# A change to a kernel

A Trainium2 kernel in raw Bass. Each change is traced through the code before it is run; then its result is given, and at the end why.

## The inputs

The reference program's inputs, by name, type and shape:

~~~text
x: float32 [2, 1024, 256]
itok_B_0_63: int32 [2]
itok_B_0_2: int32 [2]
L0_cond_W: float32 [64, 256, 256]
L0_cond_b: float32 [64, 256]
L1_cond_wi: float32 [5, 256, 1024]
L1_cond_wo: float32 [5, 1024, 256]
L1_cond_swi: float32 [2, 256, 1024]
L1_cond_swo: float32 [2, 1024, 256]
L1_cond_g1: float32 [768, 256]
L1_cond_g2: float32 [256, 3]
~~~

## The kernel

This version passes the check below.

~~~python
from contextlib import ExitStack
import concourse.bass as bass
from concourse import mybir
P = 128
F32 = mybir.dt.float32
F32R = mybir.dt.float32r
I32 = mybir.dt.int32
ALU = mybir.AluOpType
ACT = mybir.ActivationFunctionType
AX = mybir.AxisListType
TOK = 512
DC = 2
SHARED = 2
GROUPS = 4
DIRECT = 2
WARMUP = 16
SLOTS = 3
RAW_A21, RAW_S = 896, 1024
RAW = RAW_S + 4 * P
WO, A11, A12, A22, S1, S2, S3, S4 = 0, 512, 640, 768, 896, 1024, 1152, 1280
A21 = S1
SPLIT = S4 + P
PLAIN = A22 + P
PAIRS = [((0, 0), (0, 1)), ((1, 1), (1, 0)), ((0, 0), (1, 0)), ((1, 1), (0, 1))]
PASSES = [(0, 0), (0, 1), (1, 2), (2, 2), (1, 3), (2, 3)]
KEPT = 4
N = len(PASSES) * GROUPS
PAD = 40
PARTS = [(0, 0, 0), (0, 0, 1), (0, 1, 1), (1, 1, 0), (1, 1, 1), (1, 0, 1)]
ORDER = [0, 2, 1, 3]
NTH = [1, 3, 2, 4]
def build(nc, x_t, cat_w, cat_b, mlp_w, mlp_ids, cat_ids, g1, g2, out_t):
    B, _, _, S = x_t.shape
    D = DC * P
    HALVES = S // TOK
    CATS = cat_w.shape[0]
    BANKS = mlp_w.shape[0]
    EXPERTS = BANKS - SHARED
    assert B == 2 and HALVES == 2
    with ExitStack() as ctx:
        def sb(name, shape, dt=F32, within=ctx):
            return within.enter_context(nc.sbuf_tensor(name, shape, dt))
        def psum(name):
            return ctx.enter_context(nc.psum_tensor(name, [P, TOK], F32))
        def sem(name):
            return ctx.enter_context(nc.semaphore(name))
        x1 = sb("x1", [P, B, HALVES, DC, TOK])
        part_hi = sb("part_hi", [P, len(PARTS), TOK], F32R)
        part_lo = sb("part_lo", [P, len(PARTS), TOK], F32R)
        t_raw = sb("t_raw", [P, 4, TOK])
        t_hi = sb("t_hi", [P, 2, 4, TOK], F32R)
        t_lo = sb("t_lo", [P, 2, 4, TOK], F32R)
        staged = sb("staged", [P, 2, RAW])
        m_hi = sb("m_hi", [P, SLOTS, SPLIT], F32R)
        m_lo = sb("m_lo", [P, SLOTS, SPLIT], F32R)
        with ExitStack() as early:
            w_raw = sb("w_raw", [P, B, DC * D], F32, early)
            w_hi = sb("w_hi", [P, B, DC * D], F32R, early)
            w_lo = sb("w_lo", [P, B, DC * D], F32R, early)
        kept = sb("kept", [P, 3, TOK])
        g1_sb = sb("g1_sb", [P, 3 * DC, D])
        g2_sb = sb("g2_sb", [P, DC, 3])
        bias = sb("bias", [P, B, DC])
        ones = sb("ones", [P, P])
        gate_part = sb("gate_part", [P, B, D])
        gate_h = sb("gate_h", [P, B * DC])
        logit_half = sb("logit_half", [P, B, 3])
        logit_part = sb("logit_part", [P, B, 3])
        neg_max = sb("neg_max", [P, B])
        exps = sb("exps", [P, B, 3])
        exp_sum = sb("exp_sum", [P, B])
        inv_sum = sb("inv_sum", [P, B])
        mix = sb("mix", [P, B, 3])
        table = sb("table", [P, 1])
        sb("fill", [P, PAD])
        h_hi = sb("h_hi", [P, 2, 4, TOK], F32R)
        h_lo = sb("h_lo", [P, 2, 4, TOK], F32R)
        with ExitStack() as early:
            x_hi = sb("x_hi", [P, B, HALVES, DC, TOK], F32R, early)
            x_lo = sb("x_lo", [P, B, HALVES, DC, TOK], F32R, early)
        y = sb("y", [P, KEPT, 2, DC * TOK])
        acc = [[psum(f"acc{s}{d}") for d in range(DC)] for s in range(2)]
        chain = psum("chain")
        left = psum("left")
        right = psum("right")
        corner = psum("corner")
        hidden = [left, chain, corner, right]
        x_loaded = [[[sem(f"x_loaded{b}{t}{d}") for d in range(DC)] for t in range(HALVES)] for b in range(B)]
        w_loaded = [[sem(f"w_loaded{b}{d}") for d in range(DC)] for b in range(B)]
        bias_loaded = [sem(f"bias_loaded{b}") for b in range(B)]
        staged_loaded = [sem(f"staged_loaded{i}") for i in range(2)]
        wo_loaded = [sem(f"wo_loaded{i}") for i in range(DIRECT)]
        g_loaded = sem("g_loaded")
        ones_ready = sem("ones_ready")
        x_hi_ready = [sem(f"x_hi_ready{b}") for b in range(B)]
        x_first_hi = sem("x_first_hi")
        x_split = [[sem(f"x_split{b}{t}") for t in range(HALVES)] for b in range(B)]
        w_hi_ready = sem("w_hi_ready")
        w_split = [sem(f"w_split{b}") for b in range(B)]
        layer0_done = sem("layer0_done")
        x1_ready = sem("x1_ready")
        part_hi_ready = sem("part_hi_ready")
        part_split = sem("part_split")
        b12_hi_ready = sem("b12_hi_ready")
        b12_split = sem("b12_split")
        t_ready = sem("t_ready")
        t_hi_ready = sem("t_hi_ready")
        t_split = sem("t_split")
        sums_ready = sem("sums_ready")
        m_hi_ready = sem("m_hi_ready")
        m_split = sem("m_split")
        direct_done = sem("direct_done")
        chain_done = sem("chain_done")
        left_done = sem("left_done")
        right_done = sem("right_done")
        kept_ready = sem("kept_ready")
        hidden_ready = sem("hidden_ready")
        h_hi_ready = sem("h_hi_ready")
        h_split = sem("h_split")
        outputs_done = sem("outputs_done")
        y_first = sem("y_first")
        y_second = sem("y_second")
        gate_sums = sem("gate_sums")
        gate_hidden_done = sem("gate_hidden_done")
        gate_steps = sem("gate_steps")
        logits_done = sem("logits_done")
        neg_max_ready = sem("neg_max_ready")
        exps_ready = sem("exps_ready")
        inv_ready = sem("inv_ready")
        mix_ready = sem("mix_ready")
        added = [[sem(f"added{b}{t}") for t in range(HALVES)] for b in range(B)]
        last_added = sem("last_added")
        out_written = sem("out_written")
        def x1_part(b, t, d):
            return x1[:, b, t, d, :]
        def x1_tile(b, t):
            return x1[:, b, t, :, :].rearrange("p d n -> p (d n)")
        def x_part(tensor, b, t, d):
            return tensor[:, b, t, d, :]
        def y_part(q, side, d):
            return y[:, q, side, d * TOK:(d + 1) * TOK]
        def part_no(tile, d):
            return PARTS.index((*tile, d))
        def load_x(eng, b, t):
            for d in range(DC):
                eng.dma_start(x1_part(b, t, d), x_t[b][:, d, t * TOK:(t + 1) * TOK]).then_inc(x_loaded[b][t][d], 16)
        def group_weights(bank, j, columns):
            return mlp_w[bank, j % GROUPS:j % GROUPS + 1, :, columns].rearrange("a k p n -> p (a k n)")
        def load_group(eng, bank, j):
            if j < DIRECT:
                eng.dma_start(staged[:, j % 2, A11:RAW_S], group_weights(bank, j, slice(A11, RAW_S))).then_inc(staged_loaded[j % 2], 16)
                eng.dma_start(staged[:, j % 2, WO:A11], group_weights(bank, j, slice(WO, A11))).then_inc(wo_loaded[j], 16)
            else:
                eng.dma_start(staged[:, j % 2, 0:RAW_S], group_weights(bank, j, slice(0, RAW_S))).then_inc(staged_loaded[j % 2], 16)
        def nth(j, i):
            return i + 1 if j < DIRECT else NTH[i]
        def first_part(j):
            return j + 1 if j < DIRECT else 2 * j + 1
        def second_part(j):
            return DIRECT + j + 1 if j < DIRECT else 2 * j + 2
        def before(j, each):
            return (j - DIRECT) * each
        def tile_used(j, i):
            return 8 * j + DC * (i + 1)
        def acc_done(q, side, d):
            return 8 * (q * GROUPS + GROUPS - 1) + 4 * side + DC + d + 1
        block = ctx.enter_context(nc.Block())
        @block.sync
        def _(sp):
            def load_layer0(b):
                cat = sp.value_load(cat_ids[0:1, b:b + 1], min_val=0, max_val=CATS - 1)
                for d in range(DC):
                    sp.dma_start(w_raw[:, b, d * D:(d + 1) * D], cat_w[bass.ds(cat, 1), :, d].rearrange("a p n -> p (a n)")
                                 ).then_inc(w_loaded[b][d], 16)
                sp.dma_start(bias[:, b, :], cat_b[bass.ds(cat, 1)].rearrange("a p d -> p (a d)")).then_inc(bias_loaded[b], 16)
            load_layer0(0)
            for q, (kind, _) in enumerate(PASSES):
                if kind == 0:
                    mlp = sp.value_load(mlp_ids[0:1, q:q + 1], min_val=0, max_val=EXPERTS - 1)
                    bank = bass.ds(mlp, 1)
                else:
                    bank = slice(EXPERTS + kind - 1, EXPERTS + kind)
                for j in range(q * GROUPS, (q + 1) * GROUPS):
                    if j >= 2:
                        sp.wait_ge(m_split, second_part(j - 2))
                    load_group(sp, bank, j)
                    if j == 1:
                        for t in range(HALVES):
                            load_x(sp, 1, t)
                        load_layer0(1)
                if q == 0:
                    sp.wait_ge(layer0_done, B * HALVES * DC)
                    sp.dma_start(g1_sb[:], g1).then_inc(g_loaded, 16)
                    sp.dma_start(g2_sb[:], g2).then_inc(g_loaded, 16)
            for b in range(B):
                sp.wait_ge(added[b][0], 3)
                sp.dma_start(out_t[b, :, :, 0:TOK], x1[:, b, 0, :, :]).then_inc(out_written, 16)
            for n, (b, t) in enumerate(PAIRS[PASSES[-1][1]]):
                for d in range(DC):
                    sp.wait_ge(last_added, n * DC + d + 1)
                    sp.dma_start(out_t[b, :, d, t * TOK:(t + 1) * TOK], x1_part(b, t, d)).then_inc(out_written, 16)
            sp.wait_ge(out_written, 16 * (B + 2 * DC))
        @block.gpsimd
        def _(pool):
            def subtract(out, a, b):
                return nc.gpsimd.tensor_tensor(out, a, b, ALU.subtract)
            def split_first(j, second):
                at, to = (WO, A11) if second else (A11, RAW_S)
                pool.wait_ge(m_hi_ready, second_part(j) if second else first_part(j))
                subtract(m_lo[:, j % SLOTS, at:to], staged[:, j % 2, at:to], m_hi[:, j % SLOTS, at:to].bitcast(F32)).then_inc(m_split, 1)
            def split_group(j):
                raw = staged[:, j % 2, :]
                pool.wait_ge(staged_loaded[j % 2], 16 * (j // 2 + 1))
                a11, a12, a22, a21 = (raw[:, at:at + P] for at in (A11, A12, A22, RAW_A21))
                s1, s2, s3, s4 = (raw[:, RAW_S + i * P:RAW_S + (i + 1) * P] for i in range(4))
                n = before(j, 4)
                nc.gpsimd.tensor_tensor(s1, a21, a22, ALU.add).then_inc(sums_ready, 1)
                subtract(s3, a11, a21).then_inc(sums_ready, 1)
                pool.wait_ge(sums_ready, n + 1)
                subtract(s2, s1, a11).then_inc(sums_ready, 1)
                pool.wait_ge(sums_ready, n + 3)
                subtract(s4, a12, s2).then_inc(sums_ready, 1)
                pool.wait_ge(m_hi_ready, first_part(j))
                subtract(m_lo[:, j % SLOTS, 0:PLAIN], raw[:, 0:PLAIN], m_hi[:, j % SLOTS, 0:PLAIN].bitcast(F32)).then_inc(m_split, 1)
                pool.wait_ge(m_hi_ready, second_part(j))
                subtract(m_lo[:, j % SLOTS, S1:SPLIT], raw[:, RAW_S:RAW], m_hi[:, j % SLOTS, S1:SPLIT].bitcast(F32)).then_inc(m_split, 1)
            def pair_sums(pair):
                (b, t), (c, u) = PAIRS[pair]
                t1, t2, t3, t4 = (t_raw[:, i, :] for i in range(4))
                if pair:
                    pool.wait_ge(t_split, 4 * pair)
                subtract(t1, x1_part(c, u, 0), x1_part(b, t, 0)).then_inc(t_ready, 1)
                pool.wait_ge(t_ready, 4 * pair + 1)
                subtract(t2, x1_part(c, u, 1), t1).then_inc(t_ready, 1)
                subtract(t3, x1_part(c, u, 1), x1_part(c, u, 0)).then_inc(t_ready, 1)
                pool.wait_ge(t_ready, 4 * pair + 2)
                subtract(t4, x1_part(b, t, 1), t2).then_inc(t_ready, 1)
            def split_sums(pair):
                for i in range(4):
                    pool.wait_ge(t_hi_ready, 4 * pair + i + 1)
                    subtract(t_lo[:, pair % 2, i, :], t_raw[:, i, :], t_hi[:, pair % 2, i, :].bitcast(F32)).then_inc(t_split, 1)
            split_first(0, False)
            split_first(1, False)
            for d in range(DC):
                pool.wait_ge(x_hi_ready[1], d + 1)
                subtract(x_part(x_lo, 1, 0, d), x1_part(1, 0, d), x_part(x_hi, 1, 0, d).bitcast(F32)).then_inc(x_split[1][0], 1)
            split_first(0, True)
            split_first(1, True)
            pool.wait_ge(x1_ready, 4)
            pair_sums(0)
            for j in range(DIRECT, N):
                split_group(j)
                if j in (3, 5, 9):
                    pair = (3, 5, 9).index(j) + 1
                    pool.wait_ge(x1_ready, 8)
                    pair_sums(pair)
                if j in (4, 7, 11):
                    split_sums((4, 7, 11).index(j) + 1)
        @block.scalar
        def _(act):
            def split_first_hi(j, second):
                at, to = (WO, A11) if second else (A11, RAW_S)
                if second:
                    act.wait_ge(wo_loaded[j], 16)
                else:
                    act.wait_ge(staged_loaded[j % 2], 16)
                nc.scalar.copy(m_hi[:, j % SLOTS, at:to], staged[:, j % 2, at:to]).then_inc(m_hi_ready, 1)
            def split_hi(j):
                if j >= SLOTS:
                    act.wait_ge(outputs_done, tile_used(j - SLOTS, 3))
                act.wait_ge(staged_loaded[j % 2], 16 * (j // 2 + 1))
                nc.scalar.copy(m_hi[:, j % SLOTS, 0:PLAIN], staged[:, j % 2, 0:PLAIN]).then_inc(m_hi_ready, 1)
            def split_hi_sums(j):
                act.wait_ge(sums_ready, before(j + 1, 4))
                nc.scalar.copy(m_hi[:, j % SLOTS, S1:SPLIT], staged[:, j % 2, RAW_S:RAW]).then_inc(m_hi_ready, 1)
            def x_hi_of(b, t, d):
                act.wait_ge(x_loaded[b][t][d], 16)
                nc.scalar.copy(x_part(x_hi, b, t, d), x1_part(b, t, d)).then_inc(x_hi_ready[b], 1)
            def w_hi_of(b, d):
                act.wait_ge(w_loaded[b][d], 16)
                nc.scalar.copy(w_hi[:, b, d * D:(d + 1) * D], w_raw[:, b, d * D:(d + 1) * D]).then_inc(w_hi_ready, 1)
            def part_hi_of(n):
                b, t, d = PARTS[n]
                act.wait_ge(x1_ready, b * 4 + t * DC + d + 1)
                nc.scalar.copy(part_hi[:, n, :], x1_part(b, t, d)).then_inc(part_hi_ready, 1)
            def keep(j, n):
                act.wait_ge(chain_done, before(j, 4) + n + 1)
                if j > DIRECT:
                    act.wait_ge(hidden_ready, before(j, 3))
                nc.scalar.copy(kept[:, n, :], chain[:]).then_inc(kept_ready, 1)
            def hidden_hi(j, i):
                if j >= 2:
                    act.wait_ge(outputs_done, tile_used(j - 2, i))
                if j < DIRECT:
                    act.wait_ge(direct_done, 4 * j + i + 1)
                elif i == 1:
                    act.wait_ge(chain_done, before(j, 4) + 4)
                else:
                    act.wait_ge(hidden_ready, before(j, 3) + {0: 1, 2: 2, 3: 3}[i])
                nc.scalar.activation(h_hi[:, j % 2, i, :], hidden[i][:], ACT.Relu).then_inc(h_hi_ready, 1)
            def t_hi_of(pair, i):
                if pair >= 2:
                    act.wait_ge(right_done, before((pair - 1) * GROUPS, 2))
                act.wait_ge(t_ready, 4 * pair + i + 1)
                nc.scalar.copy(t_hi[:, pair % 2, i, :], t_raw[:, i, :]).then_inc(t_hi_ready, 1)
            load_x(act, 0, 0)
            act.wait_ge(ones_ready, 1)
            nc.scalar.activation(table[:], ones[:, 0:1], ACT.Relu)
            load_x(act, 0, 1)
            for d in range(DC):
                w_hi_of(0, d)
            for d in range(DC):
                x_hi_of(0, 1, d)
            split_first_hi(0, False)
            part_hi_of(0)
            part_hi_of(1)
            act.wait_ge(x1_ready, 3)
            nc.scalar.copy(t_hi[:, 1, 0, :], x1_part(0, 1, 0)).then_inc(b12_hi_ready, 1)
            part_hi_of(2)
            split_first_hi(1, False)
            hidden_hi(0, 0)
            x_hi_of(1, 0, 0)
            hidden_hi(0, 1)
            x_hi_of(1, 0, 1)
            hidden_hi(0, 2)
            split_first_hi(0, True)
            hidden_hi(0, 3)
            for d in range(DC):
                w_hi_of(1, d)
            split_first_hi(1, True)
            for d in range(DC):
                x_hi_of(1, 1, d)
            for i in range(4):
                hidden_hi(1, i)
            for n in range(4):
                t_hi_of(0, n)
            split_hi(DIRECT)
            split_hi_sums(DIRECT)
            for j in range(DIRECT, N):
                keep(j, 0)
                if j + 1 < N:
                    split_hi(j + 1)
                keep(j, 1)
                hidden_hi(j, 0)
                if j + 1 < N:
                    split_hi_sums(j + 1)
                keep(j, 2)
                hidden_hi(j, 2)
                hidden_hi(j, 1)
                hidden_hi(j, 3)
                q = j // GROUPS - 1
                if j % GROUPS == 0 and 0 <= q < KEPT:
                    for d in range(DC):
                        act.wait_ge(outputs_done, acc_done(q, 0, d))
                        nc.scalar.copy(y_part(q, 0, d), acc[0][d][:]).then_inc(y_first, 1)
                if j == 2:
                    for n in range(3, 6):
                        part_hi_of(n)
                for pair, first in ((1, 2), (2, 5), (3, 9)):
                    if j in (first, first + 1):
                        for n in range((j - first) * 2, (j - first) * 2 + 2):
                            t_hi_of(pair, n)
                if j == 4 * GROUPS + 3:
                    act.wait_ge(logits_done, 1)
                    act.wait_ge(neg_max_ready, 1)
                    for b in range(B):
                        nc.scalar.activation(exps[:, b, :], left[:, 8 + b * 3:11 + b * 3], ACT.Exp, bias=neg_max[:, b:b + 1],
                                             accum_out=exp_sum[:, b:b + 1]).then_inc(exps_ready, 1)
        @block.vector
        def _(dve):
            def subtract(out, a, b):
                return nc.vector.tensor_tensor(out, a, b, ALU.subtract)
            def make_x1(b, t, d):
                dve.wait_ge(layer0_done, b * 4 + t * DC + d + 1)
                nc.vector.scalar_tensor_tensor(out=x1_part(b, t, d), in0=acc[t][d][:], scalar=bias[:, b, d:d + 1],
                                               in1=x1_part(b, t, d), op0=ALU.add, op1=ALU.add).then_inc(x1_ready, 1)
            def part_lo_of(n):
                dve.wait_ge(part_hi_ready, n + 1)
                subtract(part_lo[:, n, :], x1_part(*PARTS[n]), part_hi[:, n, :].bitcast(F32)).then_inc(part_split, 1)
            def hidden_lo(j, i):
                dve.wait_ge(h_hi_ready, 4 * j + nth(j, i))
                nc.vector.scalar_tensor_tensor(out=h_lo[:, j % 2, i, :], in0=hidden[i][:], scalar=0.0,
                                               in1=h_hi[:, j % 2, i, :].bitcast(F32), op0=ALU.max, op1=ALU.subtract
                                               ).then_inc(h_split, 1)
            def add_kept(out, product, n):
                nc.vector.tensor_tensor(out[:], product[:], kept[:, n, :], ALU.add).then_inc(hidden_ready, 1)
            def gate_partial(q):
                kind, pair = PASSES[q]
                for side, (b, t) in enumerate(PAIRS[pair]):
                    if t:
                        continue
                    for d in range(DC):
                        row = g1_sb[:, kind * DC + d, :]
                        first_token = y[:, q, side, d * TOK:d * TOK + 1]
                        if side == 0:
                            dve.wait_ge(y_first, q * DC + d + 1)
                        else:
                            dve.wait_ge(y_second, q * DC + d + 1)
                        if kind == 0 and d == 0:
                            dve.wait_ge(g_loaded, 32)
                            nc.vector.tensor_scalar(gate_part[:, b, :], row, first_token, None, ALU.mult).then_inc(gate_sums, 1)
                        else:
                            dve.wait_ge(gate_sums, gate_count[0])
                            nc.vector.scalar_tensor_tensor(out=gate_part[:, b, :], in0=row, scalar=first_token,
                                                           in1=gate_part[:, b, :], op0=ALU.mult, op1=ALU.add
                                                           ).then_inc(gate_sums, 1)
                        gate_count[0] += 1
            gate_count = [0]
            def gate_logits():
                dve.wait_ge(gate_hidden_done, 1)
                nc.vector.tensor_scalar(gate_h[:], left[:, 0:B * DC], 0.0, None, ALU.max).then_inc(gate_steps, 1)
                dve.wait_ge(gate_steps, 1)
                for b in range(B):
                    nc.vector.tensor_scalar(logit_half[:, b, :], g2_sb[:, 0, :], gate_h[:, b * DC:b * DC + 1], None,
                                            ALU.mult).then_inc(gate_steps, 1)
                for b in range(B):
                    dve.wait_ge(gate_steps, b + 2)
                    nc.vector.scalar_tensor_tensor(out=logit_part[:, b, :], in0=g2_sb[:, 1, :],
                                                   scalar=gate_h[:, b * DC + 1:b * DC + 2], in1=logit_half[:, b, :],
                                                   op0=ALU.mult, op1=ALU.add).then_inc(gate_steps, 1)
            def gate_max():
                dve.wait_ge(logits_done, 1)
                nc.vector.tensor_reduce(neg_max[:], left[:, 8:8 + B * 3].rearrange("p (b k) -> p b k", b=B), AX.X, ALU.max,
                                        negate=True).then_inc(neg_max_ready, 1)
            def gate_softmax():
                dve.wait_ge(exps_ready, B)
                nc.vector.reciprocal(inv_sum[:], exp_sum[:]).then_inc(inv_ready, 1)
                dve.wait_ge(inv_ready, 1)
                for b in range(B):
                    nc.vector.tensor_scalar(mix[:, b, :], exps[:, b, :], inv_sum[:, b:b + 1], None, ALU.mult).then_inc(mix_ready, 1)
                dve.wait_ge(mix_ready, B)
            def add_tile(q, side):
                kind, pair = PASSES[q]
                b, t = PAIRS[pair][side]
                if kind and t == 0:
                    dve.wait_ge(added[b][t], kind)
                nc.vector.scalar_tensor_tensor(out=x1_tile(b, t), in0=y[:, q, side, :], scalar=mix[:, b, kind:kind + 1],
                                               in1=x1_tile(b, t), op0=ALU.mult, op1=ALU.add).then_inc(added[b][t], 1)
            def add_acc(q, side, d):
                kind, pair = PASSES[q]
                b, t = PAIRS[pair][side]
                dve.wait_ge(outputs_done, acc_done(q, side, d))
                if kind == 1:
                    dve.wait_ge(added[b][t], 1)
                else:
                    dve.wait_ge(added[b][t], 2 + d)
                nc.vector.scalar_tensor_tensor(out=x1_part(b, t, d), in0=acc[side][d][:], scalar=mix[:, b, kind:kind + 1],
                                               in1=x1_part(b, t, d), op0=ALU.mult, op1=ALU.add
                                               ).then_inc(last_added if kind == 2 else added[b][t], 1)
            def w_lo_of(b, d):
                dve.wait_ge(w_hi_ready, b * DC + d + 1)
                at = slice(d * D, (d + 1) * D)
                subtract(w_lo[:, b, at], w_raw[:, b, at], w_hi[:, b, at].bitcast(F32)).then_inc(w_split[b], 1)
            def x_lo_of(b, t, d):
                dve.wait_ge(x_hi_ready[b], b * t * DC + d + 1)
                subtract(x_part(x_lo, b, t, d), x1_part(b, t, d), x_part(x_hi, b, t, d).bitcast(F32)).then_inc(x_split[b][t], 1)
            nc.vector.memset(ones[:], 1.0).then_inc(ones_ready, 1)
            for d in range(DC):
                dve.wait_ge(x_loaded[0][0][d], 16)
                nc.vector.tensor_copy(x_part(x_hi, 0, 0, d), x1_part(0, 0, d)).then_inc(x_first_hi, 1)
                dve.wait_ge(x_first_hi, d + 1)
                subtract(x_part(x_lo, 0, 0, d), x1_part(0, 0, d), x_part(x_hi, 0, 0, d).bitcast(F32)).then_inc(x_split[0][0], 1)
            for d in range(DC):
                w_lo_of(0, d)
            for d in range(DC):
                x_lo_of(0, 1, d)
            dve.wait_ge(bias_loaded[0], 16)
            make_x1(0, 0, 0)
            make_x1(0, 0, 1)
            part_lo_of(0)
            part_lo_of(1)
            make_x1(0, 1, 0)
            make_x1(0, 1, 1)
            dve.wait_ge(b12_hi_ready, 1)
            subtract(t_lo[:, 1, 0, :], x1_part(0, 1, 0), t_hi[:, 1, 0, :].bitcast(F32)).then_inc(b12_split, 1)
            part_lo_of(2)
            for i in range(4):
                hidden_lo(0, i)
            for d in range(DC):
                w_lo_of(1, d)
            for d in range(DC):
                x_lo_of(1, 1, d)
            dve.wait_ge(bias_loaded[1], 16)
            make_x1(1, 0, 0)
            for i in range(4):
                hidden_lo(1, i)
            make_x1(1, 0, 1)
            make_x1(1, 1, 0)
            make_x1(1, 1, 1)
            for i in range(4):
                dve.wait_ge(t_hi_ready, i + 1)
                subtract(t_lo[:, 0, i, :], t_raw[:, i, :], t_hi[:, 0, i, :].bitcast(F32)).then_inc(t_split, 1)
            for j in range(DIRECT, N):
                q = (j - 1) // GROUPS - 1
                dve.wait_ge(left_done, before(j, 1) + 1)
                dve.wait_ge(kept_ready, before(j, 3) + 1)
                add_kept(left, left, 0)
                if j % GROUPS == 1 and q >= 0:
                    for d in range(DC):
                        if q < KEPT:
                            dve.wait_ge(outputs_done, acc_done(q, 1, d))
                            nc.vector.tensor_copy(y_part(q, 1, d), acc[1][d][:]).then_inc(y_second, 1)
                        else:
                            add_acc(q, 1, d)
                hidden_lo(j, 0)
                dve.wait_ge(right_done, before(j, 2) + 1)
                dve.wait_ge(kept_ready, before(j, 3) + 3)
                add_kept(corner, right, 2)
                hidden_lo(j, 2)
                if j == KEPT * GROUPS + GROUPS:
                    add_acc(KEPT, 0, 0)
                dve.wait_ge(right_done, before(j, 2) + 2)
                add_kept(right, right, 1)
                hidden_lo(j, 1)
                if j == KEPT * GROUPS + GROUPS:
                    add_acc(KEPT, 0, 1)
                hidden_lo(j, 3)
                if j == 2:
                    for n in range(3, 6):
                        part_lo_of(n)
                if j % GROUPS == 1 and 0 <= q < KEPT:
                    gate_partial(q)
                if j == KEPT * GROUPS + 2:
                    gate_logits()
                if j == KEPT * GROUPS + 3:
                    gate_max()
                    gate_softmax()
                    add_tile(0, 1)
                    add_tile(1, 0)
                if j == KEPT * GROUPS + 5:
                    add_tile(0, 0)
                    add_tile(1, 1)
                if j == KEPT * GROUPS + 6:
                    add_tile(2, 0)
                    add_tile(2, 1)
                if j == KEPT * GROUPS + 7:
                    add_tile(3, 0)
                    add_tile(3, 1)
            for side in range(2):
                for d in range(DC):
                    add_acc(len(PASSES) - 1, side, d)
        @block.tensor
        def _(pe):
            def three(out, w, at, slot, hi, lo, start, stop):
                for n, (half, moving) in enumerate(((m_hi, hi), (m_hi, lo), (m_lo, hi))):
                    last = nc.tensor.matmul(out[:], half[:, slot, at:at + P], moving, start=(start and n == 0),
                                            stop=(stop and n == 2), skip_group_check=True)
                return last
            def layer0(b, t, d):
                for i in range(DC):
                    at = i * D + d * P
                    for n, (w, x) in enumerate(((w_hi, x_hi), (w_hi, x_lo), (w_lo, x_hi))):
                        if t == d == n == 0:
                            pe.wait_ge(w_hi_ready, b * DC + i + 1)
                        if d == n == 0:
                            pe.wait_ge(x_split[b][t], i + 1)
                        if t == d == 0 and n == 2:
                            pe.wait_ge(w_split[b], i + 1)
                        if b and i == n == 0:
                            pe.wait_ge(x1_ready, t * DC + d + 1)
                        last = nc.tensor.matmul(acc[t][d][:], w[:, b, at:at + P], x_part(x, b, t, i),
                                                start=(i == n == 0), stop=(i == DC - 1 and n == 2))
                last.then_inc(layer0_done, 1)
            def part(n):
                return part_hi[:, n, :], part_lo[:, n, :]
            def t_sum(pair, i):
                return t_hi[:, pair % 2, i, :], t_lo[:, pair % 2, i, :]
            def direct(j, i):
                slot = j % SLOTS
                if i == 0:
                    pe.wait_ge(m_split, first_part(j))
                if j == i == 0:
                    pe.wait_ge(part_split, 2)
                if j == 0 and i == 2:
                    pe.wait_ge(b12_split, 1)
                    pe.wait_ge(part_split, 3)
                if j:
                    pe.wait_ge(h_split, 4 * (j - 1) + nth(j - 1, i))
                blocks = (A11, A12) if i in (0, 3) else (A21, A22)
                if i < 2:
                    moving = (part(0), part(1))
                else:
                    moving = (t_sum(1, 0), part(2))
                three(hidden[i], m_hi, blocks[0], slot, *moving[0], True, False)
                three(hidden[i], m_hi, blocks[1], slot, *moving[1], False, True).then_inc(direct_done, 1)
            def product(j, n):
                q = j // GROUPS
                pair = PASSES[q][1]
                alpha, beta = PAIRS[pair]
                new_pair = j % GROUPS == 0 or j == DIRECT
                slot = j % SLOTS
                if n == 1:
                    pe.wait_ge(m_split, first_part(j))
                    pe.wait_ge(h_split, 4 * (j - 1) + nth(j - 1, 1))
                    if new_pair:
                        pe.wait_ge(part_split, 1 + max(part_no(alpha, 0), part_no(alpha, 1), part_no(beta, 1)))
                    three(chain, m_hi, A11, slot, *part(part_no(alpha, 0)), True, True).then_inc(chain_done, 1)
                if n == 2:
                    if j == KEPT * GROUPS + 3:
                        pe.wait_ge(gate_steps, 1)
                    if j == KEPT * GROUPS + 4:
                        pe.wait_ge(neg_max_ready, 1)
                        pe.wait_ge(exps_ready, B)
                    three(left, m_hi, A12, slot, *part(part_no(alpha, 1)), True, True).then_inc(left_done, 1)
                if n == 6:
                    if new_pair:
                        pe.wait_ge(t_split, 4 * pair + 2)
                    pe.wait_ge(m_split, second_part(j))
                    pe.wait_ge(kept_ready, before(j, 3) + 1)
                    three(chain, m_hi, S2, slot, *t_sum(pair, 1), False, True).then_inc(chain_done, 1)
                if n == 5:
                    pe.wait_ge(h_split, 4 * (j - 1) + nth(j - 1, 3))
                    three(right, m_hi, S1, slot, *t_sum(pair, 0), True, True).then_inc(right_done, 1)
                if n == 7:
                    if new_pair:
                        pe.wait_ge(t_split, 4 * pair + 3)
                    pe.wait_ge(kept_ready, before(j, 3) + 2)
                    three(chain, m_hi, S3, slot, *t_sum(pair, 2), False, True).then_inc(chain_done, 1)
                if n == 4:
                    if new_pair:
                        pe.wait_ge(t_split, 4 * pair + 4)
                    pe.wait_ge(kept_ready, before(j, 3) + 3)
                    three(chain, m_hi, A22, slot, *t_sum(pair, 3), False, True).then_inc(chain_done, 1)
                if n == 3:
                    pe.wait_ge(hidden_ready, before(j, 3) + 2)
                    three(right, m_hi, S4, slot, *part(part_no(beta, 1)), False, True).then_inc(right_done, 1)
            def output(j, u):
                i, d = u // DC, u % DC
                side, f = i // 2, (0, 1, 1, 0)[i]
                q = j // GROUPS
                first, final = j % GROUPS == 0 and i in (0, 2), j % GROUPS == GROUPS - 1 and i in (1, 3)
                if d == 0:
                    pe.wait_ge(h_split, 4 * j + nth(j, i))
                if u == 0 and j < DIRECT:
                    pe.wait_ge(m_split, second_part(j))
                if first:
                    if q == 0:
                        pe.wait_ge(x1_ready, 4 + side * DC + d + 1)
                    elif q <= KEPT:
                        pe.wait_ge((y_first, y_second)[side], (q - 1) * DC + d + 1)
                    else:
                        b, t = PAIRS[PASSES[q][1]][side]
                        pe.wait_ge(added[b][t], 2 + d)
                last = three(acc[side][d], m_hi, WO + f * D + d * P, j % SLOTS,
                             h_hi[:, j % 2, i, :], h_lo[:, j % 2, i, :], first, final)
                last.then_inc(outputs_done, 1)
            pe.wait_ge(ones_ready, 1)
            for _ in range(WARMUP):
                nc.tensor.matmul(left[:, 0:P], ones[:], ones[:], start=True, stop=True)
            def layer0_of(b):
                for t in range(HALVES):
                    for d in range(DC):
                        layer0(b, t, d)
            layer0_of(0)
            for j in range(DIRECT):
                for i in range(4):
                    direct(j, i)
            layer0_of(1)
            for u in range(8):
                output(0, u)
            for j in range(DIRECT, N):
                product(j, 1)
                product(j, 2)
                output(j - 1, 0)
                product(j, 6)
                product(j, 5)
                output(j - 1, 1)
                product(j, 7)
                output(j - 1, 2)
                output(j - 1, 3)
                if j == KEPT * GROUPS + 2:
                    pe.wait_ge(h_split, 4 * j + NTH[0])
                    pe.wait_ge(gate_sums, 12)
                    for b in range(B):
                        for d in range(DC):
                            last = nc.tensor.matmul(left[:, b * DC + d:b * DC + d + 1], gate_part[:, b, d * P:(d + 1) * P],
                                                    ones[:, 0:1], start=True, stop=True)
                    last.then_inc(gate_hidden_done, 1)
                if j == KEPT * GROUPS + 3:
                    pe.wait_ge(h_split, 4 * j + NTH[0])
                    pe.wait_ge(gate_steps, 1 + 2 * B)
                    nc.tensor.matmul(left[:, 8:8 + B * 3], ones[:], logit_part[:].rearrange("p b k -> p (b k)"),
                                     start=True, stop=True).then_inc(logits_done, 1)
                product(j, 4)
                product(j, 3)
                for u in range(4, 8):
                    output(j - 1, u)
            for u in range(8):
                output(N - 1, u)
def kernel(x, itok_B_0_63, itok_B_0_2, L0_cond_W, L0_cond_b, L1_cond_wi, L1_cond_wo, L1_cond_swi, L1_cond_swo,
           L1_cond_g1, L1_cond_g2):
    import numpy as np
    import concourse.bacc as bacc
    from concourse.bass_utils import run_bass_kernel_spmd
    B, S, D = x.shape
    E, _, F = L1_cond_wi.shape
    K = F // (2 * P)
    def feature_major(a, axis):
        a = np.asarray(a)
        return np.swapaxes(a.reshape(*a.shape[:axis], -1, P, *a.shape[axis + 1:]), axis, axis + 1)
    wi = np.concatenate([np.asarray(L1_cond_wi), np.asarray(L1_cond_swi)])
    wo = np.concatenate([np.asarray(L1_cond_wo), np.asarray(L1_cond_swo)])
    n = len(wi)
    wi = wi.reshape(n, DC, P, K, 2, P).transpose(0, 3, 4, 1, 2, 5)
    wo = wo.reshape(n, K, 2, P, D).transpose(0, 1, 3, 2, 4).reshape(n, K, P, 2 * D)
    mlp_w = np.concatenate([wo, wi[:, :, 0, 0], wi[:, :, 0, 1], wi[:, :, 1, 1], wi[:, :, 1, 0]], axis=-1)
    arrays = {
        "x_t": np.asarray(x).reshape(B, S, DC, P).transpose(0, 3, 2, 1),
        "cat_w": feature_major(L0_cond_W, 1),
        "cat_b": feature_major(L0_cond_b, 1),
        "mlp_w": mlp_w,
        "mlp_ids": np.asarray(itok_B_0_2)[None],
        "cat_ids": np.asarray(itok_B_0_63)[None],
        "g1": feature_major(L1_cond_g1, 0),
        "g2": feature_major(L1_cond_g2, 0),
    }
    arrays = {name: np.ascontiguousarray(a) for name, a in arrays.items()}
    nc = bacc.Bacc("TRN2", target_bir_lowering=False, num_devices=1)
    aps = [nc.dram_tensor(name, a.shape, mybir.dt.from_np(a.dtype), kind="ExternalInput").ap()
           for name, a in arrays.items()]
    out_t = nc.dram_tensor("out_t", (B, P, DC, S), F32, kind="ExternalOutput").ap()
    build(nc, *aps, out_t)
    result = run_bass_kernel_spmd(nc, [arrays], core_ids=[0])
    got = result.results[0]["out_t"]
    return np.ascontiguousarray(got.transpose(0, 3, 2, 1)).reshape(B, S, D)
~~~

## The check

Each version is built for the chip and then run in the instruction-level simulator with its race detector on. The run must end, and the outputs must be finite and agree with the reference within bounds. A version can fail by a data race, a semaphore race, a deadlock, NaN or inf, wrong values, a read of memory that it has not written, or a refusal by the build. The simulator fills memory that was never written with NaN and refuses most reads of bytes that still belong to an earlier tile. The race detector takes semaphore waits and drains, with what follows from them, as order. Queue order serves between TensorE's matmuls and transposes, except in the row-tile case below; on another engine it does not order a compute instruction's write after an earlier compute instruction's read, whatever the distance. It also counts as data races, when nothing orders them, two engines on one PSUM bank and 32-partition quadrant, reads included; two matmuls from different row tiles of one tiling mode into one bank and quadrant; and two Pool instructions in which different Q7 cores both read or both write the same 16 partitions, the cores being counted from each operand's start partition. A wait on an engine's compute instruction covers its earlier compute instructions. Most reads of SBUF or PSUM bytes last written under another tensor's name are refused, padding included.

## Change 1, to the kernel above

~~~diff
--- before.py
+++ after.py
@@ -85,6 +85,7 @@
         right = psum("right")
         corner = psum("corner")
         hidden = [left, chain, corner, right]
+        last_bank = [left, chain]
         x_loaded = [[[sem(f"x_loaded{b}{t}{d}") for d in range(DC)] for t in range(HALVES)] for b in range(B)]
         w_loaded = [[sem(f"w_loaded{b}{d}") for d in range(DC)] for b in range(B)]
         bias_loaded = [sem(f"bias_loaded{b}") for b in range(B)]
@@ -163,6 +164,8 @@
         def tile_used(j, i):
             return 8 * j + DC * (i + 1)
         def acc_done(q, side, d):
+            if q == len(PASSES) - 1 and side == 1:
+                return 8 * (N - 1) + 6 if d == 0 else 8 * (N - 1)
             return 8 * (q * GROUPS + GROUPS - 1) + 4 * side + DC + d + 1
         block = ctx.enter_context(nc.Block())
         @block.sync
@@ -197,9 +200,11 @@
                 sp.dma_start(out_t[b, :, :, 0:TOK], x1[:, b, 0, :, :]).then_inc(out_written, 16)
             for n, (b, t) in enumerate(PAIRS[PASSES[-1][1]]):
                 for d in range(DC):
-                    sp.wait_ge(last_added, n * DC + d + 1)
-                    sp.dma_start(out_t[b, :, d, t * TOK:(t + 1) * TOK], x1_part(b, t, d)).then_inc(out_written, 16)
-            sp.wait_ge(out_written, 16 * (B + 2 * DC))
+                    sp.wait_ge(last_added, n * DC + d + 2)
+                    columns = slice(0, TOK // 2 if n * DC + d == 2 * DC - 1 else TOK)
+                    sp.dma_start(out_t[b, :, d, t * TOK:(t + 1) * TOK][:, columns], x1_part(b, t, d)[:, columns]
+                                 ).then_inc(out_written, 16)
+            sp.wait_ge(out_written, 16 * (B + 2 * DC + 1))
         @block.gpsimd
         def _(pool):
             def subtract(out, a, b):
@@ -366,6 +371,10 @@
                     for b in range(B):
                         nc.scalar.activation(exps[:, b, :], left[:, 8 + b * 3:11 + b * 3], ACT.Exp, bias=neg_max[:, b:b + 1],
                                              accum_out=exp_sum[:, b:b + 1]).then_inc(exps_ready, 1)
+            b, t = PAIRS[PASSES[-1][1]][1]
+            act.wait_ge(last_added, 2 * DC + 2)
+            act.dma_start(out_t[b, :, DC - 1, t * TOK + TOK // 2:(t + 1) * TOK], x1_part(b, t, DC - 1)[:, TOK // 2:]
+                          ).then_inc(out_written, 16)
         @block.vector
         def _(dve):
             def subtract(out, a, b):
@@ -536,14 +545,22 @@
                 if j == KEPT * GROUPS + 7:
                     add_tile(3, 0)
                     add_tile(3, 1)
-            for side in range(2):
-                for d in range(DC):
-                    add_acc(len(PASSES) - 1, side, d)
+            q = len(PASSES) - 1
+            for side, d in ((1, 1), (0, 0), (0, 1), (1, 0)):
+                add_acc(q, side, d)
+            b, t = PAIRS[PASSES[q][1]][1]
+            for half in range(2):
+                at = slice(half * TOK // 2, (half + 1) * TOK // 2)
+                dve.wait_ge(last_added, 1)
+                dve.wait_ge(outputs_done, 8 * (N - 1) + 8 + 2 * half)
+                nc.vector.scalar_tensor_tensor(out=x1_part(b, t, DC - 1)[:, at], in0=last_bank[half][:, at],
+                                               scalar=mix[:, b, 2:3], in1=x1_part(b, t, DC - 1)[:, at],
+                                               op0=ALU.mult, op1=ALU.add).then_inc(last_added, 1)
         @block.tensor
         def _(pe):
-            def three(out, w, at, slot, hi, lo, start, stop):
+            def three(out, w, at, slot, hi, lo, start, stop, columns=slice(0, TOK)):
                 for n, (half, moving) in enumerate(((m_hi, hi), (m_hi, lo), (m_lo, hi))):
-                    last = nc.tensor.matmul(out[:], half[:, slot, at:at + P], moving, start=(start and n == 0),
+                    last = nc.tensor.matmul(out[:, columns], half[:, slot, at:at + P], moving[:, columns], start=(start and n == 0),
                                             stop=(stop and n == 2), skip_group_check=True)
                 return last
             def layer0(b, t, d):
@@ -644,6 +661,12 @@
                 last = three(acc[side][d], m_hi, WO + f * D + d * P, j % SLOTS,
                              h_hi[:, j % 2, i, :], h_lo[:, j % 2, i, :], first, final)
                 last.then_inc(outputs_done, 1)
+            def last_output(i, d, columns):
+                if d == 0:
+                    pe.wait_ge(h_split, 4 * (N - 1) + nth(N - 1, i))
+                bank = acc[1][0] if d == 0 else last_bank[columns.start > 0]
+                three(bank, m_hi, WO + (0, 1, 1, 0)[i] * D + d * P, (N - 1) % SLOTS, h_hi[:, (N - 1) % 2, i, :],
+                      h_lo[:, (N - 1) % 2, i, :], d == 1 and i == 2, i == 3, columns).then_inc(outputs_done, 1)
             pe.wait_ge(ones_ready, 1)
             for _ in range(WARMUP):
                 nc.tensor.matmul(left[:, 0:P], ones[:], ones[:], start=True, stop=True)
@@ -685,8 +708,11 @@
                 product(j, 3)
                 for u in range(4, 8):
                     output(j - 1, u)
-            for u in range(8):
+            for u in range(4):
                 output(N - 1, u)
+            for d, columns in ((0, slice(0, TOK)), (1, slice(0, TOK // 2)), (1, slice(TOK // 2, TOK))):
+                for i in (2, 3):
+                    last_output(i, d, columns)
 def kernel(x, itok_B_0_63, itok_B_0_2, L0_cond_W, L0_cond_b, L1_cond_wi, L1_cond_wo, L1_cond_swi, L1_cond_swo,
            L1_cond_g1, L1_cond_g2):
     import numpy as np
~~~

### Trace

1. The hunks, in order.
- `last_bank = [left, chain]`: a Python list of two existing PSUM banks.
- `acc_done`: new thresholds on `outputs_done` for q=5, side 1.
- SP tail: waits on `last_added` become `n * DC + d + 2`, the last store shrinks to 256 columns, and the `out_written` total becomes 16*(B+2*DC+1).
- ACT tail: a wait on `last_added` and a DMA of the other 256 columns.
- DVE tail: `add_acc` reordered, plus two half-width accumulations into `x1` from `left` and `chain`.
- `three`: gains `columns`.
- `last_output`: new, writes `acc[1][0]`, `left` and `chain`.
- PE tail: four `output` calls, then six `last_output` calls.

2. Constants. N = 24 and the last pass is q=5 with PASSES[5] = (2, 3). PAIRS[3] = ((1,1),(0,1)), so side 1 is tile (0,1). PE increments `outputs_done` 8 times per j, giving 184 after `output(22, 7)`. `output(23, 0..3)` gives 185 to 188. The `last_output` calls give 189 (i=2, d=0), 190 (i=3, d=0), 191 and 192 (d=1, columns 0:256), and 193 and 194 (d=1, columns 256:512).

3. Do the new `acc_done` values name the right writes? Side 0 stays 184+3+d: 187 is u=2 (i=1, d=0), the last write to `acc[0][0]`, and 188 is the last to `acc[0][1]`. Side 1, d=0 gives `8 * (N - 1) + 6` = 190, the last write to `acc[1][0]`. Side 1, d=1 gives 184, which is `output(22, 7)` with i=3, d=1, the last write that `acc[1][1]` now receives. In passing, q=4 still takes the old formula. All increments come from PE, whose matmuls complete in program order by the Trainium skill's TensorE page.

4. Does DVE's early read of `acc[1][1]` meet a PE write? After 184, PE writes `acc[0][0]`, `acc[0][1]`, `acc[1][0]`, `left` and `chain`. None is that bank, and each `psum` is [P, 512] fp32, one whole bank. No collision.

5. That read sees a group whose `stop` never came: `final` needs j=23 and i=3 for d=1, and that call is gone. Is the value sound? The Trainium skill's PSUM page says that `last_mm` has no observable effect and that a synchronised read of a partial sum within a group is allowed. The matmuls in `three` carry `skip_group_check=True`, so the group check is asked to stand aside. The sum for j=20..22 is there. Whether the simulator objects to an open group at the read is not printed; this is the residual risk.

6. Is the arithmetic complete? Old j=23 work on `acc[1][1]` was i=2 with f=1 and i=3 with f=0, at `WO + f * D + d * P`. `last_output` uses `(0, 1, 1, 0)[i]`, so the same weights, slot 23 % 3 = 2 and `h_hi[:, 1, i, :]`. The d=1 pairs go to `left[:, 0:256]` and then `chain[:, 256:512]`, because `columns.start > 0` selects index 0 and then 1. DVE reads `last_bank[half][:, at]` with at = 0:256 and 256:512. The columns match. Scaling both parts by `mix[:, 0, 2:3]` gives the old sum.

7. Accumulation bits. For d=1, i=2, `start` is true on n=0 only, so the bits of the bank are cleared and the half is overwritten; the other two matmuls and i=3 add. For d=0, `start` is false and `acc[1][0]` continues its sum from j=22. The halves use different banks, so the second start does not clear the first half's bits.

8. Is old content of `left` and `chain` still being read? `left` at j=23 is written by `product(23, 2)`, changed by `add_kept(left, left, 0)`, and read by `hidden_hi(23, 0)` and `hidden_lo(23, 0)`. `chain` is read by `keep(23, n)`, `hidden_hi(23, 1)` and `hidden_lo(23, 1)`. The d=0 calls wait `h_split` at 92+2 = 94 and 92+4 = 96. Value 96 is `hidden_lo(23, 3)`, DVE's last of the four, so it covers DVE's earlier reads. It waited `h_hi_ready` 96, which covers ACT's reads and the earlier `keep` copies. Both banks are free before d=1 starts, in PE order.

9. Are the operands of `last_output` ready? h slots 2 and 3 by those two waits. The WO part of `m_lo` by `pe.wait_ge(m_split, second_part(j))` in `product(23, 6)`, earlier on PE. `m_hi` follows, since Pool waited `m_hi_ready` before that split.

10. DVE tail by hand. The order (1,1), (0,0), (0,1), (1,0) raises `last_added` to 1, 2, 3, 4. The first call waits `added[0][1]` at 3: `add_tile(0, 1)` gives 1 and `add_acc(4, 1, d)` at j=21 gives 2 and 3, so it is met. Side 0, tile (1,1): `add_tile(1, 0)` plus two `add_acc(4, 0, d)` at j=20... the line says `j == KEPT * GROUPS + GROUPS`, which is 20, but `add_tile(1, 0)` is at j=19, so `added[1][1]` reaches 3. Met.

11. Half 0 waits `last_added` 1 and `outputs_done` 184+8 = 192; half 1 waits 194. Does `last_added` 1 order the read-modify-write of `x1_part(0, 1, 1)` behind the first `add_acc`? All increments come from DVE in order, so the first one belongs to that instruction. The halves touch disjoint columns, so no wait between them is needed. While half 0 reads `left`, PE may be writing `chain`, a different bank. One PSUM input and one SBUF input per instruction is legal.

12. SP and ACT tails. SP waits 2, 3, 4, 5 for (1,1) d=0, (1,1) d=1, (0,1) d=0 and the first half of (0,1) d=1. These match values 2, 3, 4 and half 0 at 5. Half 1 writes columns 256:512 while SP's DMA reads 0:256, so those bytes are disjoint. ACT waits 2*2+2 = 6, which is half 1, and stores columns 256:512 to t*512+256 onward. Together the tile is written once.

13. `out_written`: SP issues 2 + 4 stores and ACT one, 7 in all. The wait is 16*(2+4+1) = 112, the full sum, so no subset of completions satisfies it. ACT reaches its tail without needing SP, and no cycle forms: PE's tail waits only on `h_split`, which DVE raises inside its loop.

14. `three` with `columns`. Earlier callers get `out[:, 0:512]` and `moving[:, 0:512]`, the same access as before. A 256-column output at byte 1024 stays within one bank and is aligned. Chained slicing of an access pattern already occurs in `raw[:, at:at + P]`. Local names `b`, `t` and `q` in the ACT and DVE functions are not free variables of their helpers, each of which sets its own.

15. Weighing. No count, bank or byte range disagrees. The riskiest new access is DVE's read of `acc[1][1]` with its group open, ordered by `8 * (N - 1)` = 184 and backed by the PSUM page; the reuse of `left` and `chain` closes on `h_split` 96. The forecast is a pass, with a small chance that the open group is rejected.

Verdict before the run: it passes the check (chance of passing: 84 in 100).

### Result

The version passed the check. It also gave the right result on a Trainium2 chip.

## Why change 1 passed

A near version failed with a data race:

~~~text
PsumBankConflict: PSUM bank conflict (core 0): DVE READ(acc11) and the earlier PE WRITE(acc11) both use PSUM bank 3, partitions 0-31, and nothing orders them: the earlier instruction is PE instruction #1161 and engine DVE is only synchronized with PE instructions through #1155.
Prior Instruction I-3308 :  PE Matmult out=[dt.float32@acc11_set+256:[[512, 128], [1, 256]]] in=[dt.float32r@h_hi_set+3840:[[4096, 128], [1, 256]], dt.float32r@m_lo_set+2944:[[4224, 128], [1, 128]]] start_tensor_calc=False stop_tensor_calc=True tile_size=(128, 128) tile_position=(0, 0)  update:S[outputs_done]++1
[cut]
~~~

From that version to this one (the hunks that bear on the fault; 2 others are left out):

~~~diff
--- before.py
+++ after.py
@@ -86,4 +86,5 @@
         corner = psum("corner")
         hidden = [left, chain, corner, right]
+        last_bank = [left, chain]
         x_loaded = [[[sem(f"x_loaded{b}{t}{d}") for d in range(DC)] for t in range(HALVES)] for b in range(B)]
         w_loaded = [[sem(f"w_loaded{b}{d}") for d in range(DC)] for b in range(B)]
@@ -165,5 +166,5 @@
         def acc_done(q, side, d):
             if q == len(PASSES) - 1 and side == 1:
-                return 8 * q * GROUPS + 8 * (GROUPS - 1) + 6 + 4 * d
+                return 8 * (N - 1) + 6 if d == 0 else 8 * (N - 1)
             return 8 * (q * GROUPS + GROUPS - 1) + 4 * side + DC + d + 1
         block = ctx.enter_context(nc.Block())
@@ -546,12 +547,12 @@
                     add_tile(3, 1)
             q = len(PASSES) - 1
-            for side, d in ((0, 0), (0, 1), (1, 0)):
+            for side, d in ((1, 1), (0, 0), (0, 1), (1, 0)):
                 add_acc(q, side, d)
             b, t = PAIRS[PASSES[q][1]][1]
-            dve.wait_ge(added[b][t], 2 + DC - 1)
             for half in range(2):
                 at = slice(half * TOK // 2, (half + 1) * TOK // 2)
-                dve.wait_ge(outputs_done, acc_done(q, 1, DC - 1) - 2 + 2 * half)
-                nc.vector.scalar_tensor_tensor(out=x1_part(b, t, DC - 1)[:, at], in0=acc[1][DC - 1][:, at],
+                dve.wait_ge(last_added, 1)
+                dve.wait_ge(outputs_done, 8 * (N - 1) + 8 + 2 * half)
+                nc.vector.scalar_tensor_tensor(out=x1_part(b, t, DC - 1)[:, at], in0=last_bank[half][:, at],
                                                scalar=mix[:, b, 2:3], in1=x1_part(b, t, DC - 1)[:, at],
                                                op0=ALU.mult, op1=ALU.add).then_inc(last_added, 1)
@@ -664,6 +665,7 @@
                 if d == 0:
                     pe.wait_ge(h_split, 4 * (N - 1) + nth(N - 1, i))
-                three(acc[1][d], m_hi, WO + (0, 1, 1, 0)[i] * D + d * P, (N - 1) % SLOTS, h_hi[:, (N - 1) % 2, i, :],
-                      h_lo[:, (N - 1) % 2, i, :], False, i == 3, columns).then_inc(outputs_done, 1)
+                bank = acc[1][0] if d == 0 else last_bank[columns.start > 0]
+                three(bank, m_hi, WO + (0, 1, 1, 0)[i] * D + d * P, (N - 1) % SLOTS, h_hi[:, (N - 1) % 2, i, :],
+                      h_lo[:, (N - 1) % 2, i, :], d == 1 and i == 2, i == 3, columns).then_inc(outputs_done, 1)
             pe.wait_ge(ones_ready, 1)
             for _ in range(WARMUP):
~~~

The easiest place to break is the last accumulation on DVE. Half 0 is read while PE still computes half 1. Disjoint columns do not help: the check counts two engines on one PSUM bank and 32-partition quadrant as a race, and the PSUM skill page says disjoint columns of a bank still collide.

`bank = acc[1][0] if d == 0 else last_bank[columns.start > 0]` keeps it right. Columns 0:256 go to `left`, done at `outputs_done` 192; columns 256:512 go to `chain`, done at 194. DVE waits `8 * (N - 1) + 8 + 2 * half`, 192 then 194, so reading `left` overlaps only writes to `chain`.

The near version put both halves in `acc[1][d]`, bank 3. Its old formula gave 194, so half 0 also waited 192. The message names PE #1161, a write at `acc11_set+256`, with DVE synchronized through #1155. The six-matmul gap is two `three` calls, 194 against 192, and half 1 waits 194, so the read is half 0.

The split leaves the j=20..22 sum in `acc[1][1]`. DVE adds it at 184, after which PE no longer writes that bank. `left` and `chain` are free by `h_split` 96, and `dve.wait_ge(last_added, 1)` orders the later updates of `x1`.

The trace in hindsight. The forecast was right. Steps 6 and 11 decided it: separate banks for the two halves, with waits at 192 and 194; steps 4 and 8 closed the bank reuse. Step 13 is false in "ACT reaches its tail without needing SP": `split_hi` waits on `staged_loaded`, which SP's loads raise. No cycle follows, because SP issues every group load before its tail waits. The other counts recompute: 184, 190, 192, 194, `h_split` 94 and 96, `last_added` 1 to 6, and 7 stores for 112. The open doubt in step 5, a read of `acc[1][1]` with its group still open, is settled: the simulator accepted it, and the separate chip run gave the right result. Step 11 mentions the bank difference in one clause, though it is the point the near version failed on.

To carry over. When a final PSUM result is cut into column halves so that DVE can read one while PE writes the other, check that the halves lie in different banks (or quadrants), since disjoint columns of one bank still conflict. Then recount the waits and confirm the borrowed banks' last readers.
